# A change to a kernel

A Trainium2 kernel in raw Bass. Each change is traced through the code before it is run; then its result is given, and at the end why.

## The inputs

From the reference program:

~~~python
kernel_name = 'mk_conv_attn_hybrid_d4_conv_nhwc256_r2_5c16b1'
~~~

The reference program's inputs, by name, type and shape:

~~~text
x: float32 [1, 32, 32, 128]
L0_conv_qkv_w: float32 [384, 128]
L0_conv_qkv_b: float32 [384]
L0_conv_proj_w: float32 [128, 128]
L0_conv_proj_b: float32 [128]
L0_conv_rpb: float32 [8, 13, 13]
L1_conv_wq_proj: float32 [128, 128]
L1_conv_bq_proj: float32 [128]
L1_conv_wk_proj: float32 [128, 128]
L1_conv_bk_proj: float32 [128]
L1_conv_wv_proj: float32 [128, 128]
L1_conv_bv_proj: float32 [128]
L1_conv_wq_a: float32 [128, 128]
L1_conv_bq_a: float32 [128]
L1_conv_wk_a: float32 [128, 128]
L1_conv_bk_a: float32 [128]
L1_conv_wv_a: float32 [128, 128]
L1_conv_bv_a: float32 [128]
L1_conv_wo_a: float32 [128, 128]
L1_conv_bo_a: float32 [128]
L1_conv_conv_w: float32 [5, 5, 128, 128]
L1_conv_conv_b: float32 [128]
L1_conv_ln1_g: float32 [128]
L1_conv_ln1_b: float32 [128]
L1_conv_ln2_g: float32 [128]
L1_conv_ln2_b: float32 [128]
L2_attn_Wqkv: float32 [128, 384]
L2_attn_Wproj: float32 [128, 128]
L2_attn_bproj: float32 [128]
L2_ffn_Wr: float32 [128, 8]
L2_ffn_br: float32 [8]
L2_ffn_ln_g: float32 [8, 128]
L2_ffn_ln_b: float32 [8, 128]
L2_ffn_W1: float32 [8, 128, 512]
L2_ffn_b1: float32 [8, 512]
L2_ffn_W2: float32 [8, 512, 128]
L2_ffn_b2: float32 [8, 128]
L3_attn_W_q: float32 [128, 64]
L3_attn_W_k: float32 [128, 64]
L3_attn_W_v: float32 [128, 64]
L3_attn_W_o: float32 [64, 128]
L3_attn_b_o: float32 [128]
L3_ffn_gate_w: float32 [128, 8]
L3_ffn_gate_b: float32 [8]
L3_ffn_w1: float32 [8, 128, 512]
L3_ffn_b1: float32 [8, 512]
L3_ffn_w2: float32 [8, 512, 128]
L3_ffn_b2: float32 [8, 128]
~~~

## The kernel

This version passes the check below. Parts that the changes do not touch are left out, as marked.

~~~python
from contextlib import ExitStack
import concourse.bass as bass
from concourse import mybir
P = 128
IMG = 32
T = IMG * IMG // P
N = T * P
HALF = 512
F32 = mybir.dt.float32
F32R = mybir.dt.float32r
U32 = mybir.dt.uint32
U8 = mybir.dt.uint8
ALU = mybir.AluOpType
ACT = mybir.ActivationFunctionType
AX = mybir.AxisListType
NEG = -1.0e30
FMAX = 3.4028234e38
NH8, HD8 = 8, 16
NH4, HD4 = 4, 32
KW = 7
REL = 2 * KW - 1
ROWS = P // IMG
LR = 3 * ROWS
KV = 4
HEADS = T * NH8
N0_EXP, N0_T, N0_V = 8, 12, 14
N1_EXP, N1_T, N1_V = 2, 5, 7
O_COPY, O_TURN, O_NORM, O_BACK, O_TURNED, O_PROJECT, O_ADD = 8, 9, 10, 11, 12, 13, 14
N0_ACT, N1_ACT = 4, 2
RADIUS = 32
U = 64
E = 8
FH = 512
FC = FH // P
CAP = 160
VEC = {}
# ... lines 37 to 41 left out
NVEC = sum(c for _, c in VEC.values())
ROWVEC = ["L0_conv_v_b", "L1_conv_bv_a", "L1_conv_bo_a", "L1_conv_ln1_g", "L1_conv_ln1_b", "L1_conv_ln2_g",
          "L1_conv_ln2_b", "L2_attn_bproj", "L3_attn_b_o"]
NROW = len(ROWVEC) * P + 2 * E
KINDS = {
# ... lines 47 to 89 left out
PLACE = {name: (kind, sum(c for _, c in names[:i])) for kind, names in KINDS.items() for i, (name, _) in enumerate(names)}
class Chain:
    def __init__(self, eng, sem):
        self.eng, self.sem, self.n = eng, sem, 0
    def __call__(self, ins):
        self.n += 1
        ins.then_inc(self.sem, 1)
        self.eng.wait_ge(self.sem, self.n)
def build(nc, A, out):
    with ExitStack() as ctx:
        def sb(name, shape, dt=F32):
            return ctx.enter_context(nc.sbuf_tensor(name, shape, dt))
        sems = {}
        def S(name):
            name = PLACE.get(name, (name, 0))[0]
            if name not in sems:
                sems[name] = ctx.enter_context(nc.semaphore(name))
            return sems[name]
        def at(name, k):
            return S(name), PLACE.get(name, (name, 0))[1] + k
        ps = ctx.enter_context(nc.psum_tensor("ps", [P, 8, HALF], F32))
        ident = sb("ident", [P, P])
        ones = sb("ones", [P, P])
# ... lines 113 to 140 left out
        arena = sb("arena", [P, 9216])
# ... lines 142 to 159 left out
        VW = NH8 * (HD8 + 1) + 15
        vaug = sb("vaug", [P, T, VW])
        vfil = tabs[:, 5 * N:5 * N + 2 * KV * VW].rearrange("p (b r c) -> p b r c", b=2, r=KV)
# ... lines 163 to 166 left out
        kfil = kr[:, :, :].rearrange("p a n -> p (a n)").rearrange("p (b g n) -> p b g n", b=2, g=4)
        kst = arena[:, 8 * HALF:8 * HALF + 4 * N].rearrange("p (g n) -> p g n", g=4)
# ... lines 169 to 173 left out
        pT = sb("pT", [P, 8, HALF])
# ... lines 175 to 189 left out
        topi = sb("topi", [T, 8], U32)
# ... lines 191 to 201 left out
        def row(name):
            k = ROWVEC.index(name) * P
            return rows[:, k:k + P]
        def col(name, i=0):
            k = VEC[name][0] + i
            return vcols[:, k:k + 1]
        def halves(t):
            return t[:, 0:HALF], t[:, HALF:N]
        def n0_lo(t):
            return max(t - 1, 0)
        def n0_hi(t):
            return min(t + 2, T)
        def n0_w(m):
            return P * (n0_hi(m // NH8) - n0_lo(m // NH8))
        def arena_s(t):
            return arena[:, 3072 * (t % 3):3072 * (t % 3) + 3072].rearrange("p (h k) -> p h k", h=NH8)
        def hid(e):
            return arena[:, 4096 * (e % 2):4096 * (e % 2) + 4096].rearrange("p (c n) -> p c n", c=FC)
        def by_act(m, every):
            return m % every == every - 1
        def copied(eng, name, m, every):
            if by_act(m, every):
                eng.wait_ge(*at(f"{name}_pta", (m + 1) // every))
            else:
                eng.wait_ge(*at(f"{name}_ptd", m + 1 - (m + 1) // every))
# ... lines 227 to 252 left out
        def _(pool):
            link = Chain(pool, S("pool_chain"))
            def select(ap, pattern, base, mult, op=ALU.is_ge, fill=0.0):
                return pool.affine_select(out=ap, in_=ap, pattern=pattern, base=base, channel_multiplier=mult,
                                          compare_op=op, fill=fill)
            link(pool.memset(ident[:, :], 0.0))
            select(ident[:, :], [[-1, P]], 0, 1, ALU.not_equal, 1.0).then_inc(S("ident_ready"), 1)
            pool.wait_ge(*at("ident_ready", 1))
            link(pool.memset(shift[:, :, :], 0.0))
            link(select(shift[0:REL, :, :], [[-1, IMG], [1, IMG]], -(KW - 1), 1, ALU.not_equal, 1.0))
            lo, hi = IMG - KW, KW
            link(select(shift[32:33, 0:lo, :], [[1, lo], [-1, IMG]], KW // 2, 0, ALU.is_ge, NEG))
            link(select(shift[32:33, hi:IMG, :], [[-1, IMG - hi], [1, IMG]], KW // 2 - hi, 0, ALU.is_ge, NEG))
            pool.memset(rpbT[:, :, :], 0.0).then_inc(S("rpb_zero"), 1)
            pool.wait_ge(*at("rpb_zero", 1))
            pool.memset(rpbT[32:33, :, :], 1.0).then_inc(S("shift_ready"), 1)
            pool.wait_ge(*at("shift_ready", 1))
            link(pool.memset(gavg[:, :], 0.25))
            g = gavg[:, :].rearrange("p (g i) -> p g i", i=4)
            link(select(g, [[-4, P // 4], [0, 4]], 0, 1))
            select(g, [[4, P // 4], [0, 4]], 3, -1).then_inc(S("gavg_ready"), 1)
            pool.wait_ge(*at("gavg_ready", 1))
            link(pool.memset(nhalf[:, :], -0.5))
            link(pool.memset(rmask[:, :, :], NEG))
            for r in range(ROWS):
                link(pool.memset(rmask[32 * r:32 * r + 32, 0, r + 1:r + 1 + KW], 0.0))
            link(pool.memset(rmask[:, 1, ROWS:ROWS + KW], 0.0))
            pool.memset(rmask[:, 2, 1:1 + KW], 0.0).then_inc(S("rmask_ready"), 1)
            pool.wait_ge(*at("rmask_ready", 1))
            def root(i, src, dst, n):
                pool.wait_ge(*at("var_ready", i + 1))
                pool.tensor_tensor(dst, src, nhalf[:, 0:n], ALU.pow).then_inc(S("root_ready"), 1)
                pool.wait_ge(*at("root_ready", i + 1))
            link(pool.memset(neglo[:, :], 0.0))
            for q in (1, 3):
                link(pool.memset(neglo[32 * q:32 * q + 32, 0:1], -1.0))
            pool.memset(neglo[64:128, 1:2], -1.0).then_inc(S("neglo_ready"), 1)
            pool.wait_ge(*at("neglo_ready", 1))
            def round_parts(name):
                for u in range(16):
                    pool.wait_ge(*at(f"{name}_xq" if u % 2 else f"{name}_xk", u // 2 + 1))
                    pool.tensor_copy(pT[:, 4 + u % 4, :].bitcast(F32R), pT[:, u % 4, :]).then_inc(S(f"{name}_xh"), 1)
                    pool.wait_ge(*at(f"{name}_xh", u + 1))
            root(0, gv[:, :], grs[:, :], 1)
            link(pool.memset(mask2[:, :], 1.0))
            for q in range(4):
                m = mask2[32 * q:32 * q + 32, :]
                link(select(m, [[-HD8, 2]], 0, 1))
                link(select(m, [[HD8, 2]], HD8 - 1, -1))
            link(pool.memset(mask4[:, :], 1.0))
            link(select(mask4[:, :], [[-HD4, NH4]], 0, 1))
            link(select(mask4[:, :], [[HD4, NH4]], HD4 - 1, -1))
            pool.memset(vaug[:, :, :], 1.0).then_inc(S("ones_cols"), 1)
            pool.wait_ge(*at("ones_cols", 1))
            def small_consts():
                link(pool.memset(ones[:, :], 1.0))
                link(pool.memset(upper[:, :], 1.0))
                link(select(upper[:, :], [[1, P]], 0, -1))
                link(pool.memset(band[:, :], 0.0))
                link(select(band[:, :], [[-1, P]], 0, 1, ALU.is_ge, NEG))
                link(select(band[:, :], [[1, P]], RADIUS, -1, ALU.is_ge, NEG))
                link(pool.memset(tril8[:, :, :], 1.0))
                link(select(tril8[:, :, :], [[1, E], [-1, E]], -1, 0))
                for i, v in enumerate((0.0, 10000.0, -10000.0)):
                    link(pool.memset(fills[:, i, :], v))
            def split_stacks(name):
                for t in range(T):
                    if t == 0:
                        pool.wait_ge(*at(f"{name}_st", 16))
                    if t >= 2:
                        pool.wait_ge(*at(f"{name}_s", NH8 * (t - 1)))
                    if name == "n1":
                        for j in range(KV):
                            r = pool.value_load(topi[t:t + 1, j:j + 1], min_val=0, max_val=T - 1)
                            pool.tensor_copy(kfil[:, t % 2, :, P * j:P * j + P],
                                             kst[:, :, bass.ds(r * P, P)]).then_inc(S("k_gathered"), 1)
                            pool.wait_ge(*at("k_gathered", KV * t + j + 1))
                            if t >= 2:
                                pool.wait_ge(*at("n1_pv", 2 * (t - 1)))
                            pool.tensor_copy(vfil[:, t % 2, j, :],
                                             vaug[:, bass.ds(r, 1), :]).then_inc(S("v_gathered"), 1)
                            pool.wait_ge(*at("v_gathered", KV * t + j + 1))
                    pool.tensor_tensor(qr[:, t % 2, :, :].rearrange("p (g a) n -> p g a n", a=2),
                                       qst[:, :, P * t:P * t + P].unsqueeze(2).broadcast_to([P, 4, 2, P]),
                                       mask2[:, :].unsqueeze(1).unsqueeze(3).broadcast_to([P, 4, 2, P]),
                                       ALU.mult).then_inc(S(f"{name}_qm"), 1)
                    pool.wait_ge(*at(f"{name}_qm", t + 1))
            def split_heads(name, src, mask, nh, scores, tiles=T):
                for t in range(tiles):
                    if t == 0:
                        for i in (0, 1):
                            pool.wait_ge(*at(f"{name}_q", i + 1))
                    if t >= 2:
                        pool.wait_ge(*at(scores, nh * (t - 1)))
                    pool.tensor_tensor(qm[:, t % 2, 0:nh, :],
                                       src[:, P * t:P * t + P].unsqueeze(1).broadcast_to([P, nh, P]),
                                       mask[:, :].unsqueeze(2).broadcast_to([P, nh, P]),
                                       ALU.mult).then_inc(S(f"{name}_qm"), 1)
                    pool.wait_ge(*at(f"{name}_qm", t + 1))
            round_parts("n0")
            small_consts()
            split_stacks("n0")
            pool.wait_ge(*at("n0_sr", HEADS))
            pool.memset(kvpad[:, :, :], 0.0).then_inc(S("kvpad_zero"), 1)
            pool.memset(vaug1[:, :, U:U + 1], 1.0).then_inc(S("ones_cols"), 1)
            root(1, gv[:, :], grs[:, :], 1)
            pool.wait_ge(*at("l1_kp", 2))
            pool.wait_ge(*at("l1_vp", 2))
            pool.wait_ge(*at("kvpad_zero", 1))
            for i in range(2):
                pool.tensor_tensor(kvpad[:, 2 + 16 * i:18 + 16 * i, 2:2 + IMG],
                                   halves(bT)[i].rearrange("p (r w) -> p r w", w=IMG),
                                   halves(cT)[i].rearrange("p (r w) -> p r w", w=IMG),
                                   ALU.add).then_inc(S("kvpad_ready"), 1)
            round_parts("n1")
            pool.wait_ge(*at("topi_ready", 1))
            pool.wait_ge(*at("l1_v", 2))
            pool.wait_ge(*at("conv_ps", 2))
            split_stacks("n1")
            pool.memset(vaug4[:, :, :, HD4:HD4 + 1], 1.0).then_inc(S("ones_cols"), 1)
            pool.wait_ge(*at("ones_cols", 3))
            root(2, ve[:, :], rstd[:, :], T)
            root(3, ve[:, :], rstd[:, :], T)
            root(4, ve[:, :], rstd[:, :], T)
            for t in range(0, T, 4):
                v = aK[:, t:t + 4, :]
                pool.wait_ge(*at("na_norm", t + 4))
                pool.tensor_tensor(v, v, row("L2_attn_bproj").unsqueeze(1).broadcast_to([P, 4, P]),
                                   ALU.add).then_inc(S("xb2_ready"), 1)
            split_heads("n2", aT, mask4, NH4, "n2_s")
            root(5, ve[:, :], rstd[:, :], T)
            root(6, ve[:, :], rstd[:, :], T)
            for e in range(E):
                dst = (bT, cT)[e % 2]
                if e == 0:
                    pool.wait_ge(*at("m2_xT", 2))
                if e >= 2:
                    pool.wait_ge(*at("m2_fc1", 8 * (e - 1)))
                pool.tensor_scalar(dst[:, :], nT[:, :], col("L2_ffn_ln_g", e), col("L2_ffn_ln_b", e),
                                   ALU.mult, ALU.add).then_inc(S("m2_xe"), 1)
            root(7, ve[:, :], rstd[:, :], T)
            for t in range(0, T, 4):
                v = aK[:, t:t + 4, :]
                pool.wait_ge(*at("nc_norm", t + 4))
                link(pool.tensor_tensor(v, v, row("L3_attn_b_o").unsqueeze(1).broadcast_to([P, 4, P]), ALU.add))
                pool.tensor_tensor(v, v, bK[:, t:t + 4, :], ALU.add).then_inc(S("xb3_ready"), 1)
            root(8, ve[:, :], rstd[:, :], T)
        @block.scalar
        def _(act):
            def evac2(dst, banks, ready, done, bias=None):
                for i in range(2):
                    act.wait_ge(*at(ready, i + 1))
                    if bias is None:
                        ins = act.activation(halves(dst)[i], ps[:, banks[i], :], ACT.Copy)
                    else:
                        ins = act.activation(halves(dst)[i], ps[:, banks[i], :], ACT.Identity, bias=bias)
                    ins.then_inc(S(done), 1)
            def stack_keys(name):
                for k in range(8):
                    u = 2 * k
                    act.wait_ge(*at(f"{name}_st_ps", u + 1))
                    if u >= 4:
                        act.wait_ge(*at(f"{name}_st", u - 3))
                    act.activation(pT[:, u % 4, :], ps[:, u % 4, :], ACT.Identity,
                                   bias=col(f"{name}_k_b", k // 2)).then_inc(S(f"{name}_xk"), 1)
            act.wait_ge(*at("first_in", 16))
            stack_keys("n0")
            def evac_pT(name, m, w):
                act.wait_ge(*at(f"{name}_pt", m + 1))
                if m >= 8:
                    act.wait_ge(*at(f"{name}_pv", (m - 8) // 4 + 1))
                act.activation(pT[:, m % 8, 0:w], ps[:, 4 + m % 2, 0:w], ACT.Copy).then_inc(S(f"{name}_pta"), 1)
            def o_copy(name, t, bank, rows=P):
                act.wait_ge(*at(f"{name}_ot", t + 1))
                act.activation(oT[0:rows, P * t:P * t + P], ps[0:rows, bank, 0:P], ACT.Copy).then_inc(S(f"{name}_oT"), 1)
            def output_steps(name, s):
                t, r = divmod(s - O_COPY, NH8)
                if r == 0 and 0 <= t < T:
                    act.wait_ge(*at(f"{name}_pv", 2 * t + 2))
                    act.activation(vsb[:, :, :], ps[:, 6 + t % 2, 0:2 * P].rearrange("p (a n) -> p a n", a=2),
                                   ACT.Copy).then_inc(S(f"{name}_vc"), 1)
                t, r = divmod(s - O_TURNED, NH8)
                if r == 0 and 0 <= t < T:
                    o_copy(name, t, 6 + t % 2)
            for s in range(HEADS + N0_V + 17):
# ... lines 438 to 462 left out
                output_steps("n1", s - N1_V)
# ... lines 464 to 496 left out
            for s in range(T + 4):
# ... lines 498 to 504 left out
                if 0 <= t < T:
                    act.wait_ge(*at("n3_pt", 2 * t + 2))
                    if t >= 2:
                        act.wait_ge(*at("n3_pv", t - 1))
                    act.activation(pT[:, 2 * (t % 2) + 1, :], ps[:, 3, :], ACT.Copy).then_inc(S("n3_pta"), 1)
                if s >= 4:
                    o_copy("n3", s - 4, 4 + (s - 4) % 2, U)
# ... lines 512 to 514 left out
        def _(pe):
            def mm(dst, lhsT, rhs, start=True, stop=True):
                return pe.matmul(dst, lhsT, rhs, start=start, stop=stop, skip_group_check=True)
            def turn4(bank, srcs, cols=P, rows=P):
                for j, src in enumerate(srcs):
                    ins = pe.transpose(ps[0:rows, bank, cols * j:cols * j + cols], src, ident[0:cols, 0:cols])
                return ins
            def product(ready, banks, w, src, rows=P):
                for i in range(2):
                    mm(ps[0:rows, banks[i], :], w, halves(src)[i]).then_inc(S(ready), 1)
            def values(ready, banks, src, w, n):
                for t in range(T):
                    ins = mm(ps[:, banks[t // 4], n * (t % 4):n * (t % 4) + n], src[:, P * t:P * t + P], w)
                    if t % 4 == 3:
                        ins.then_inc(S(ready), 1)
            def tokens_to_channels(ready, banks, src, norm):
                for i in range(2):
                    pe.wait_ge(*at(norm, 4 * i + 4))
                    turn4(banks[i], [src[:, 4 * i + j, :] for j in range(4)]).then_inc(S(ready), 1)
            def bias_columns(part):
                if part == 0:
                    pe.wait_ge(*at("shift_ready", 1))
                    pe.wait_ge(*at("rpb_in", 16))
                if part:
                    pe.wait_ge(*at("tab_ready", 3))
                for jj in range(16):
                    for r in range(ROWS):
                        ins = mm(ps[32 * r:32 * r + 32, 4 + jj // 4, 128 * (jj % 4):128 * (jj % 4) + NH8 * LR],
                                 shift[:, 16 * part + jj, :], rpbT[:, :, 3 - r:3 - r + LR])
                ins.then_inc(S("bias_ps"), 1)
            bias_columns(0)
            def group_average(i, bank):
                if i == 0:
                    pe.wait_ge(*at("gavg_ready", 1))
                pe.wait_ge(*at("gn_stats", i + 1))
                mm(ps[:, bank, 0:2], gavg[:, :], ge[:, :]).then_inc(S("gn_avg"), 1)
# ... lines 551 to 554 left out
            def stack_products(name, k_src, k_w, q_src, q_w):
                for u in range(16):
                    w, src = (q_w, q_src) if u % 2 else (k_w, k_src)
                    g, i = divmod(u // 2, 2)
                    if u >= 4:
                        pe.wait_ge(*at(f"{name}_xq" if u % 2 else f"{name}_xk", (u - 4) // 2 + 1))
                    for q in range(4):
                        ins = mm(ps[32 * q:32 * q + 32, u % 4, :], w[:, 32 * g:32 * g + 32], halves(src)[i])
                    ins.then_inc(S(f"{name}_st_ps"), 1)
            stack_products("n0", nT, w0[:, 1, :], nT, w0[:, 0, :])
            pe.wait_ge(*at("n0_xk", 8))
            pe.wait_ge(*at("n0_xq", 8))
            values("n0_v_ps", (0, 1), nT, w0[:, 2, :], P)
            bias_columns(1)
            pe.wait_ge(*at("n0_st", 16))
            pe.wait_ge(*at("n0_v", 2))
            pe.wait_ge(*at("tab_ready", 6))
            pe.wait_ge(*at("ones_cols", 1))
            def attention(name, scores, s_free, t_lag, v_lag, srcs, values_of, every, project):
                for s in range(HEADS + v_lag + 17):
                    t, r = divmod(s - v_lag - O_TURN, NH8)
                    if r == 0 and 0 <= t < T:
                        pe.wait_ge(*at(f"{name}_vc", t + 1))
                        for i in range(2):
                            ins = pe.transpose(ps[:, 6 + t % 2, P * i:P * i + P], vsb[:, i, :], ident[:, :])
                        ins.then_inc(S(f"{name}_vt"), 1)
                    t, r = divmod(s - v_lag - O_PROJECT, NH8)
                    if r == 0 and 0 <= t < T:
                        pe.wait_ge(*at(f"{name}_oT", t + 1))
                        project(t, ps[:, 6 + t % 2, 0:P]).then_inc(S(f"{name}_proj"), 1)
                    t, r = divmod(s - v_lag - O_BACK, NH8)
                    if r == 0 and 0 <= t < T:
                        pe.wait_ge(*at(f"{name}_o", t + 1))
                        pe.transpose(ps[:, 6 + t % 2, 0:P], oK[:, t % 2, :], ident[:, :]).then_inc(S(f"{name}_ot"), 1)
                    if s < HEADS:
                        t, h = divmod(s, NH8)
                        if h == 0:
                            pe.wait_ge(*at(f"{name}_qm", t + 1))
                        if s >= 4:
                            pe.wait_ge(*at(s_free, s - 3))
                        scores(t, h, ps[:, s % 4, :]).then_inc(S(f"{name}_s"), 1)
                    m = s - t_lag
                    if 0 <= m < HEADS:
                        pe.wait_ge(*at(f"{name}_p", m + 1))
                        if m >= 2:
                            copied(pe, name, m - 2, every)
                        turn4(4 + m % 2, srcs(m)).then_inc(S(f"{name}_pt"), 1)
                    m = s - v_lag
                    if 0 <= m < HEADS and m % 4 == 3:
                        t, h = divmod(m - 3, NH8)
                        for i in range(4):
                            copied(pe, name, m - 3 + i, every)
                        if h == 0 and t >= 2:
                            pe.wait_ge(*at(f"{name}_add", t - 1))
                        vs = values_of(t)
                        for j, v in enumerate(vs):
                            for i in range(4):
                                k = (HD8 + 1) * (h + i)
                                ins = mm(ps[32 * i:32 * i + 32, 6 + t % 2, P * (h // 4):P * (h // 4) + P], v[:, k:k + 32],
                                         pT[:, (m - 3 + i) % 8, P * j:P * j + P], start=j == 0, stop=j == len(vs) - 1)
                        ins.then_inc(S(f"{name}_pv"), 1)
            def n0_scores(t, h, bank):
                return mm(bank[:, 0:P * (n0_hi(t) - n0_lo(t))], qr[:, t % 2, h, :], kr[:, h // 2, P * n0_lo(t):P * n0_hi(t)])
            attention("n0", n0_scores, "n0_sr", N0_T, N0_V,
                      lambda m: [arena_s(m // NH8)[:, m % NH8, P * j:P * j + P] for j in range(n0_w(m) // P)],
                      lambda t: [vaug[:, k, :] for k in range(n0_lo(t), n0_hi(t))], N0_ACT,
                      lambda t, bank: mm(bank, w0[:, 3, :], oT[:, P * t:P * t + P]))
            group_average(1, 2)
            pe.wait_ge(*at("w1_in", 16))
            pe.wait_ge(*at("g1_norm", 2))
            product("l1_qp_ps", (0, 1), w1[:, 0, :], nT)
            pe.wait_ge(*at("gn_read", 2))
            product("l1_kp_ps", (2, 3), w1[:, 1, :], nT)
            product("l1_vp_ps", (4, 5), w1[:, 2, :], nT)
            pe.wait_ge(*at("l1_qp", 2))
            pe.wait_ge(*at("l1_kp", 2))
            stack_products("n1", bT, w1[:, 4, :], aT, w1[:, 3, :])
            pe.wait_ge(*at("loc_ready", 1))
            pe.wait_ge(*at("l1_vp", 2))
            mm(ps[0:T, 6, 0:T], loc[:, 0, :], loc[:, 1, :]).then_inc(S("sloc_ps"), 1)
            pe.wait_ge(*at("n1_xk", 8))
            pe.wait_ge(*at("n1_xq", 8))
            values("l1_v_ps", (0, 1), cT, w1[:, 5, :], P)
            pe.wait_ge(*at("l1_v", 2))
            for i in range(2):
# ... lines 640 to 644 left out
            for i in range(2):
                for k in range(25):
                    dy, dx = divmod(k, 5)
                    ins = mm(ps[:, 4 + i, :], convw[:, k, :], kvpad[:, 16 * i + dy:16 * i + dy + 16, dx:dx + IMG],
                             start=k == 0, stop=k == 24)
                ins.then_inc(S("conv_ps"), 1)
            pe.wait_ge(*at("topi_ready", 1))
            for i in range(2):
                pe.wait_ge(*at("gT_ready", i + 1))
# ... lines 654 to 657 left out
            def n1_scores(t, h, bank):
                return mm(bank, qr[:, t % 2, h, :], kfil[:, t % 2, h // 2, :])
            attention("n1", n1_scores, "n1_p", N1_T, N1_V,
                      lambda m: [pS8[:, m % 8, P * j:P * j + P] for j in range(KV)], lambda t: [vfil[:, t % 2, j, :] for j in range(KV)], N1_ACT,
                      lambda t, bank: mm(bank, oT[:, P * t:P * t + P], w1[:, 6, :]))
            tokens_to_channels("na_tps", (0, 1), bK, "na_norm")
# ... lines 664 to 671 left out
            for s in range(T + 5):
# ... lines 673 to 700 left out
                if 0 <= t < T:
# ... lines 702 to 704 left out
                    mm(ps[:, 7, 0:P], oT[:, P * t:P * t + P], w2p[:, :]).then_inc(S("n2_proj"), 1)
            def router(pre, k, bank, src):
                for t in range(T):
                    ins = mm(ps[:, bank, E * t:E * t + E], src[:, P * t:P * t + P], rout[:, k, :])
                ins.then_inc(S(f"{pre}_lg_ps"), 1)
# ... lines 710 to 757 left out
            def m2_w(e, second):
                pe.wait_ge(*at("fw_in", 32))
# ... lines 760 to 814 left out
            def m3_w(e, second):
                pe.wait_ge(*at("fv_in", 2 * 16 * E))
            experts("m3", lambda e: nT, lambda e: None, m3_w)
        @block.vector
        def _(dve):
            link = Chain(dve, S("dve_chain"))
            normed = [0]
            def group_norm(i, bank, norm):
# ... lines 823 to 827 left out
                dve.scalar_tensor_tensor(ge[:, 1:2], mv[:, 0, 0:1], mv[:, 0, 0:1], mv[:, 0, 1:2],
                                         ALU.mult, ALU.add).then_inc(S("gn_stats"), 1)
                dve.wait_ge(*at("gn_avg", i + 1))
                dve.tensor_copy(gm[:, :], ps[:, bank, 0:2]).then_inc(S("gn_read"), 1)
                dve.wait_ge(*at("gn_read", i + 1))
                link(dve.scalar_tensor_tensor(gv[:, :], gm[:, 0:1], gm[:, 0:1], gm[:, 1:2], ALU.mult, ALU.subtract))
                dve.tensor_scalar(gv[:, :], gv[:, :], -1.0, 1e-5, ALU.mult, ALU.add).then_inc(S("var_ready"), 1)
                normed[0] += 1
                dve.wait_ge(*at("root_ready", normed[0]))
                for k in range(2):
                    dve.tensor_scalar(halves(nT)[k], halves(xT)[k], gm[:, 0:1], grs[:, :],
                                      ALU.subtract, ALU.mult).then_inc(S(norm), 1)
            def token_stats(src, norm):
                for t in range(T):
                    dve.bn_stats(st[:, t, :], src[:, t, :]).then_inc(S(norm + "_st"), 1)
                for t in range(T):
                    dve.wait_ge(*at(norm + "_st", t + 1))
                    dve.bn_aggr(mv[:, t, :], st[:, t, :]).then_inc(S(norm + "_mv"), 1)
                dve.wait_ge(*at(norm + "_mv", T))
                dve.tensor_scalar(ve[:, :], mv[:, :, 1], 1e-5, None, ALU.add).then_inc(S("var_ready"), 1)
            def root_of_variance():
                normed[0] += 1
                dve.wait_ge(*at("root_ready", normed[0]))
            def layer_norm(src, dst, norm):
                token_stats(src, norm)
                root_of_variance()
                for t in range(T):
                    dve.tensor_scalar(dst[:, t, :], src[:, t, :], mv[:, t, 0:1], rstd[:, t:t + 1],
                                      ALU.subtract, ALU.mult).then_inc(S(norm), 1)
            dve.wait_ge(*at("x_in", 16))
            group_norm(0, 3, "g0_norm")
            dve.wait_ge(*at("rmask_ready", 1))
            def bias_tables(part):
                dve.wait_ge(*at("bias_ps", part + 1))
                x = ps[:, 4:8, :].rearrange("p b (q c) -> p (b q) c", c=128)[:, :, 0:NH8 * LR]
                x = x.rearrange("p j (h l) -> p h l j", l=LR)
                for k, (tab, l0, l1) in enumerate(((tab_i, 0, LR), (tab_t, ROWS, LR), (tab_b, 0, 8))):
                    for h in range(0, NH8, 4):
                        ins = dve.tensor_tensor(
                            tab[:, h:h + 4, :, 16 * part:16 * part + 16], x[:, h:h + 4, l0:l1, :],
                            rmask[:, k, l0:l1].unsqueeze(1).unsqueeze(3).broadcast_to([P, 4, l1 - l0, 16]), ALU.add)
                    ins.then_inc(S("tab_ready"), 1)
            bias_tables(0)
            def stack_queries(name):
                for u in range(16 + 3):
                    if u < 16 and u % 2:
# ... lines 874 to 876 left out
                        dve.tensor_scalar(pT[:, u % 4, :], ps[:, u % 4, :], col(f"{name}_q_b", u // 4), HD8 ** -0.5,
                                          ALU.add, ALU.mult).then_inc(S(f"{name}_xq"), 1)
                    v = u - 3
                    if v >= 0:
                        g, i = divmod(v // 2, 2)
                        dst = qst if v % 2 else kr if name == "n0" else kst
                        dve.wait_ge(*at(f"{name}_xh", v + 1))
                        dve.scalar_tensor_tensor(dst[:, g, HALF * i:HALF * i + HALF], pT[:, 4 + v % 4, :],
                                                 neglo[:, 1 - v % 2:2 - v % 2], pT[:, v % 4, :],
                                                 ALU.mult, ALU.add).then_inc(S(f"{name}_st"), 1)
            dve.wait_ge(*at("first_in", 16))
            dve.wait_ge(*at("neglo_ready", 1))
            stack_queries("n0")
            def evac_values(ready, done, banks, dst, bias=None):
                for i in range(2):
                    dve.wait_ge(*at(ready, i + 1))
                    d = dst(i)
                    w = d.shape[1] * d.shape[2] * d.shape[3]
                    src = ps[:, banks[i], 0:w].rearrange("p (t h d) -> p t h d", t=4, h=d.shape[2])
                    if bias is None:
                        ins = dve.tensor_copy(d, src)
                    else:
                        ins = dve.tensor_tensor(d, src, bias.rearrange("p (h d) -> p h d", d=HD8).unsqueeze(1)
                                                .broadcast_to(list(d.shape)), ALU.add)
                    ins.then_inc(S(done), 1)
            dve.wait_ge(*at("row_in", 16))
            def vaug_heads(i):
                v = vaug[:, 4 * i:4 * i + 4, 0:NH8 * (HD8 + 1)]
                return v.rearrange("p t (h d) -> p t h d", h=NH8)[:, :, :, 0:HD8]
            dve.wait_ge(*at("ones_cols", 1))
            evac_values("n0_v_ps", "n0_v", (0, 1), vaug_heads, row("L0_conv_v_b"))
            bias_tables(1)
            def evac_pT(name, m, w):
                dve.wait_ge(*at(f"{name}_pt", m + 1))
                if m >= 8:
                    dve.wait_ge(*at(f"{name}_pv", (m - 8) // 4 + 1))
                dve.tensor_copy(pT[:, m % 8, 0:w], ps[:, 4 + m % 2, 0:w]).then_inc(S(f"{name}_ptd"), 1)
            def normalise(name, t, bank, nh, hd, step=None):
                step = step or hd + 1
                o = ps[:, bank, 0:nh * step].rearrange("p (h d) -> p h d", h=nh)
                if t >= 2:
                    dve.wait_ge(*at(f"{name}_ot", t - 1))
                link(dve.reciprocal(rs[:, t % 2, 0:nh], o[:, :, hd]))
                dve.tensor_tensor(oK[:, t % 2, 0:nh * hd].rearrange("p (h d) -> p h d", h=nh), o[:, :, 0:hd],
                                  rs[:, t % 2, 0:nh].unsqueeze(2).broadcast_to([P, nh, hd]),
                                  ALU.mult).then_inc(S(f"{name}_o"), 1)
            dve.wait_ge(*at("tab_ready", 6))
            for s in range(HEADS + N0_V + 17):
                t, r = divmod(s - N0_V - O_ADD, NH8)
                if r == 0 and 0 <= t < T:
                    dve.wait_ge(*at("n0_proj", t + 1))
                    v = xT[:, P * t:P * t + P]
                    dve.scalar_tensor_tensor(v, ps[:, 6 + t % 2, 0:P], col("L0_conv_proj_b"), v,
                                             ALU.add, ALU.add).then_inc(S("n0_add"), 1)
                t, r = divmod(s - N0_V - O_NORM, NH8)
                if r == 0 and 0 <= t < T:
                    dve.wait_ge(*at("n0_vt", t + 1))
                    normalise("n0", t, 6 + t % 2, NH8, HD8, 32)
                if s < HEADS:
                    t, h = divmod(s, NH8)
                    w = n0_w(s)
                    tab = tab_t if t == 0 else tab_b if t == T - 1 else tab_i
                    dve.wait_ge(*at("n0_s", s + 1))
                    if t >= 3 and h == 0:
                        dve.wait_ge(*at("n0_pt", NH8 * (t - 2)))
                    if t >= 2 and h == 0:
                        dve.wait_ge(*at("n0_nmx", t - 1))
                    dve.tensor_tensor_reduce(arena_s(t)[:, h, 0:w], ps[:, s % 4, 0:w],
                                             tab[:, h, :, :].rearrange("p l j -> p (l j)"), 1.0, -FMAX,
                                             ALU.add, ALU.max, mx[:, t % 2, h:h + 1]).then_inc(S("n0_sr"), 1)
                    if h == NH8 - 1:
                        dve.wait_ge(*at("n0_sr", s + 1))
                        dve.tensor_scalar(nmx[:, t, :], mx[:, t % 2, :], -1.0, None, ALU.mult).then_inc(S("n0_nmx"), 1)
                m = s - N0_T
                if 0 <= m < HEADS and not by_act(m, N0_ACT):
                    evac_pT("n0", m, n0_w(m))
            dve.wait_ge(*at("n0_add", T))
            group_norm(1, 2, "g1_norm")
            for i in range(2):
                dve.wait_ge(*at("l1_kp_ps", i + 1))
                dve.tensor_scalar(halves(bT)[i], ps[:, 2 + i, :], col("L1_conv_bk_proj"), None, ALU.add).then_inc(S("l1_kp"), 1)
            dve.wait_ge(*at("l1_qp", 2))
            dve.wait_ge(*at("l1_kp", 2))
            for i, src in enumerate((aT, bT)):
                dve.tensor_reduce(loc[:, i, :], src[:, :].rearrange("p (t n) -> p t n", t=T), AX.X,
                                  ALU.add).then_inc(S("loc_sum"), 1)
            dve.wait_ge(*at("loc_sum", 2))
            dve.tensor_scalar(loc[:, :, :], loc[:, :, :], 1.0 / P, None, ALU.mult).then_inc(S("loc_ready"), 1)
            stack_queries("n1")
            evac_values("l1_v_ps", "l1_v", (0, 1), vaug_heads, row("L1_conv_bv_a"))
            dve.wait_ge(*at("sloc_ps", 1))
            link(dve.tensor_copy(sloc[:, :], ps[0:T, 6, 0:T]))
            link(dve.max(top8[:, :], sloc[:, :]))
            dve.max_index(topi[:, :], top8[:, :], sloc[:, :]).then_inc(S("topi_ready"), 1)
            for ready, done, bank, dst, bias in (("x1t_ps", "x1_tok", 0, aK, "L1_conv_ln2_b"),
                                                 ("n1t_ps", "n1_tok", 2, bK, "L1_conv_bo_a"),
                                                 ("gt_ps", "g_tok", 6, cK, "L1_conv_ln1_b")):
                for i in range(2):
                    dve.wait_ge(*at(ready, i + 1))
                    dve.tensor_tensor(dst[:, 4 * i:4 * i + 4, :], ps[:, bank + i, :].rearrange("p (t c) -> p t c", t=4),
                                      row(bias).unsqueeze(1).broadcast_to([P, 4, P]), ALU.add).then_inc(S(done), 1)
            for s in range(HEADS + N1_V + 17):
                t, r = divmod(s - N1_V - O_ADD, NH8)
                if r == 0 and 0 <= t < T:
                    dve.wait_ge(*at("n1_proj", t + 1))
                    dve.tensor_tensor(bK[:, t, :], ps[:, 6 + t % 2, 0:P], bK[:, t, :], ALU.add).then_inc(S("n1_add"), 1)
                t, r = divmod(s - N1_V - O_NORM, NH8)
                if r == 0 and 0 <= t < T:
                    dve.wait_ge(*at("n1_vt", t + 1))
                    normalise("n1", t, 6 + t % 2, NH8, HD8, 32)
                if s < HEADS and s % 2 == 1:
                    dve.wait_ge(*at("n1_s", s + 1))
                    k = s // 2
                    if k >= 16:
                        dve.wait_ge(*at("n1_p", 2 * (k - 15)))
                    b = (s - 1) % 4
                    dve.tensor_reduce(nmx[:, k % 16, 0:2], ps[:, b:b + 2, :], AX.X, ALU.max,
                                      negate=True).then_inc(S("n1_nmx"), 1)
                m = s - N1_T
                if 0 <= m < HEADS and not by_act(m, N1_ACT):
                    evac_pT("n1", m, HALF)
            dve.wait_ge(*at("n1_add", T))
            def gained_norm(src, row_name, plus, dst, norm):
                token_stats(src, norm)
                for t in range(T):
                    dve.scalar_tensor_tensor(src[:, t, :], src[:, t, :], mv[:, t, 0:1], row(row_name),
                                             ALU.subtract, ALU.mult).then_inc(S(norm + "_gain"), 1)
                root_of_variance()
                for t in range(T):
                    dve.wait_ge(*at(norm + "_gain", t + 1))
                    dve.scalar_tensor_tensor(dst[:, t, :], src[:, t, :], rstd[:, t:t + 1], plus[:, t, :],
                                             ALU.mult, ALU.add).then_inc(S(norm), 1)
            gained_norm(bK, "L1_conv_ln1_g", cK, cK, "ln1_norm")
            dve.wait_ge(*at("ln1_norm", T))
# ... lines 1011 to 1013 left out
            for i in range(2):
                dve.wait_ge(*at("n2_q_ps", i + 1))
                dve.tensor_scalar(halves(aT)[i], ps[:, 2 + i, :], HD4 ** -0.5, None, ALU.mult).then_inc(S("n2_q"), 1)
            dve.wait_ge(*at("ones_cols", 3))
            evac_values("n2_v_ps", "n2_v", (6, 7), lambda i: vaug4[:, 4 * i:4 * i + 4, :, 0:HD4])
            dve.wait_ge(*at("xb2_ready", 2))
            for s in range(T + 5):
                if s < T:
# ... lines 1022 to 1025 left out
                    dve.tensor_tensor(v, ps[:, s % 2, :].rearrange("p (h k) -> p h k", h=NH4),
                                      band[:, :].unsqueeze(1).broadcast_to([P, NH4, P]), ALU.add).then_inc(S("n2_sr"), 1)
                    dve.wait_ge(*at("n2_sr", s + 1))
                    dve.tensor_reduce(nmx[:, s, 0:NH4], v, AX.X, ALU.max, negate=True).then_inc(S("n2_nmx"), 1)
                t = s - 1
                if 0 <= t < T:
                    dve.wait_ge(*at("n2_pt", t + 1))
                    if t >= 4:
                        dve.wait_ge(*at("n2_pv", t - 3))
                    dve.tensor_copy(pT[:, t % 4, :], ps[:, 2 + t % 2, :]).then_inc(S("n2_ptd"), 1)
                t = s - 2
                if 0 <= t < T:
# ... lines 1038 to 1040 left out
                if 0 <= t < T:
                    dve.wait_ge(*at("n2_proj", t + 1))
                    dve.tensor_tensor(aK[:, t, :], ps[:, 7, 0:P], aK[:, t, :], ALU.add).then_inc(S("n2_add"), 1)
            dve.wait_ge(*at("n2_add", T))
            def over_experts(v):
                return v.unsqueeze(2).broadcast_to([P, T, E])
# ... lines 1047 to 1063 left out
            def accumulate(pre, acc):
                for e in range(E):
                    for t in range(T):
                        if t % 4 == 0:
                            dve.wait_ge(*at(f"{pre}_fc2", 2 * e + t // 4 + 1))
                        if e:
                            dve.wait_ge(*at(f"{pre}_acc", T * (e - 1) + t + 1))
                        dve.scalar_tensor_tensor(acc[:, t, :], ps[:, 4 + 2 * (e % 2) + t // 4, P * (t % 4):P * (t % 4) + P],
                                                 cw[:, t, e:e + 1], acc[:, t, :],
                                                 ALU.mult, ALU.add).then_inc(S(f"{pre}_acc"), 1)
            layer_norm(aK, bK, "nb_norm")
            dve.wait_ge(*at("nb_norm", T))
# ... lines 1076 to 1080 left out
            link(dve.reciprocal(rsm[:, :], sm[:, :]))
            dve.tensor_tensor(cw[:, :, :], ex[:, :, :], over_experts(rsm[:, :]), ALU.mult).then_inc(S("m2_cw"), 1)
            for i in range(2):
                dve.wait_ge(*at("m2_b2_ps", i + 1))
                v = aK[:, 4 * i:4 * i + 4, :]
                dve.tensor_tensor(v, ps[:, 6 + i, :].rearrange("p (t c) -> p t c", t=4), v, ALU.add).then_inc(S("m2_b2"), 1)
            dve.wait_ge(*at("m2_b2", 2))
            accumulate("m2", aK)
            dve.wait_ge(*at("m2_acc", T * E))
            layer_norm(aK, bK, "nc_norm")
            for i in range(2):
                dve.wait_ge(*at("n3_q_ps", i + 1))
                dve.tensor_scalar(aT[0:U, HALF * i:HALF * i + HALF], ps[0:U, 2 + i, :], U ** -0.5, None,
                                  ALU.mult).then_inc(S("n3_q"), 1)
            evac_values("n3_v_ps", "n3_v", (6, 7), lambda i: vaug1[:, 4 * i:4 * i + 4, 0:U].unsqueeze(2))
            dve.wait_ge(*at("xb3_ready", 2))
            for s in range(T + 5):
# ... lines 1098 to 1101 left out
                if 0 <= t < T:
                    dve.wait_ge(*at("n3_pt", 2 * t + 1))
                    if t >= 2:
                        dve.wait_ge(*at("n3_pv", t - 1))
                    dve.tensor_copy(pT[:, 2 * (t % 2), :], ps[:, 2, :]).then_inc(S("n3_ptd"), 1)
                t = s - 2
                if 0 <= t < T:
# ... lines 1109 to 1111 left out
                if 0 <= t < T:
                    dve.wait_ge(*at("n3_proj", t + 1))
                    dve.tensor_tensor(aK[:, t, :], ps[:, 6 + t % 2, 0:P], aK[:, t, :], ALU.add).then_inc(S("n3_add"), 1)
            dve.wait_ge(*at("n3_add", T))
            layer_norm(aK, bK, "nd_norm")
# ... lines 1117 to 1125 left out
            dve.scalar_tensor_tensor(cw[:, :, :], ps[:, 3, 0:T * E].rearrange("p (t e) -> p t e", e=E), float(CAP) + 0.5,
                                     ex[:, :, :], ALU.is_lt, ALU.mult).then_inc(S("m3_cw"), 1)
            dve.wait_ge(*at("m3_cw", 1))
            dve.engine_nop().then_inc(S("m3_pos_read"), 1)
# ... lines 1130 to 1135 left out
            for t in range(T):
# ... lines 1137 to 1143 left out
                link(dve.copy_predicated(y, nanm[:, t, :], fills[:, 2, :]))
                dve.tensor_tensor(aK[:, t, :], aK[:, t, :], y, ALU.add).then_inc(S("y_ready"), 1)
def kernel(**inputs):
    import numpy as _np
# ... lines 1148 to 1150 left out
    def experts_first(w):
        return w.transpose(1, 0, 2)
    def experts_second(w):
        return w.reshape(E, FC, P, P).transpose(2, 0, 1, 3)
    def stacked(b):
        return _np.tile(b.reshape(4, 32), (1, 4)).reshape(4 * P)
# ... lines 1157 to 1178 left out
    for name, v in laid.items():
        v = _np.ascontiguousarray(v)
        arrays[f"in_{name}_dram"] = v
        args[name] = nc.dram_tensor(f"in_{name}_dram", v.shape, mybir.dt.from_np(v.dtype), kind="ExternalInput").ap()
    out = nc.dram_tensor("out_0_dram", (1, IMG, IMG, P), F32, kind="ExternalOutput").ap()
# ... lines 1184 to 1187 left out
~~~

## The check

Each version is built for the chip and then run in the instruction-level simulator with its race detector on. The run must end, and the outputs must be finite and agree with the reference within bounds. A version can fail by a data race, a semaphore race, a deadlock, NaN or inf, wrong values, a read of memory that it has not written, or a refusal by the build. The simulator fills memory that was never written with NaN and refuses most reads of bytes that still belong to an earlier tile. The race detector takes semaphore waits and drains, with what follows from them, as order. Queue order serves between TensorE's matmuls and transposes, except in the row-tile case below; on another engine it does not order a compute instruction's write after an earlier compute instruction's read, whatever the distance. It also counts as data races, when nothing orders them, two engines on one PSUM bank and 32-partition quadrant, reads included; two matmuls from different row tiles of one tiling mode into one bank and quadrant; and two Pool instructions in which different Q7 cores both read or both write the same 16 partitions, the cores being counted from each operand's start partition. A wait on an engine's compute instruction covers its earlier compute instructions. Most reads of SBUF or PSUM bytes last written under another tensor's name are refused, padding included.

## Change 1, to the kernel above

~~~diff
--- before.py
+++ after.py
@@ -288,10 +288,12 @@
                 link(pool.memset(neglo[32 * q:32 * q + 32, 0:1], -1.0))
             pool.memset(neglo[64:128, 1:2], -1.0).then_inc(S("neglo_ready"), 1)
             pool.wait_ge(*at("neglo_ready", 1))
+            def copy(dst, src):
+                return pool.tensor_scalar(dst, src, 1.0, 0.0, ALU.mult, ALU.add)
             def round_parts(name):
                 for u in range(16):
                     pool.wait_ge(*at(f"{name}_xq" if u % 2 else f"{name}_xk", u // 2 + 1))
-                    pool.tensor_copy(pT[:, 4 + u % 4, :].bitcast(F32R), pT[:, u % 4, :]).then_inc(S(f"{name}_xh"), 1)
+                    copy(pT[:, 4 + u % 4, :].bitcast(F32R), pT[:, u % 4, :]).then_inc(S(f"{name}_xh"), 1)
                     pool.wait_ge(*at(f"{name}_xh", u + 1))
             root(0, gv[:, :], grs[:, :], 1)
             link(pool.memset(mask2[:, :], 1.0))
@@ -321,22 +323,20 @@
                         pool.wait_ge(*at(f"{name}_st", 16))
                     if t >= 2:
                         pool.wait_ge(*at(f"{name}_s", NH8 * (t - 1)))
-                    if name == "n1":
-                        for j in range(KV):
-                            r = pool.value_load(topi[t:t + 1, j:j + 1], min_val=0, max_val=T - 1)
-                            pool.tensor_copy(kfil[:, t % 2, :, P * j:P * j + P],
-                                             kst[:, :, bass.ds(r * P, P)]).then_inc(S("k_gathered"), 1)
-                            pool.wait_ge(*at("k_gathered", KV * t + j + 1))
-                            if t >= 2:
-                                pool.wait_ge(*at("n1_pv", 2 * (t - 1)))
-                            pool.tensor_copy(vfil[:, t % 2, j, :],
-                                             vaug[:, bass.ds(r, 1), :]).then_inc(S("v_gathered"), 1)
-                            pool.wait_ge(*at("v_gathered", KV * t + j + 1))
                     pool.tensor_tensor(qr[:, t % 2, :, :].rearrange("p (g a) n -> p g a n", a=2),
                                        qst[:, :, P * t:P * t + P].unsqueeze(2).broadcast_to([P, 4, 2, P]),
                                        mask2[:, :].unsqueeze(1).unsqueeze(3).broadcast_to([P, 4, 2, P]),
                                        ALU.mult).then_inc(S(f"{name}_qm"), 1)
                     pool.wait_ge(*at(f"{name}_qm", t + 1))
+                    if name == "n1":
+                        if t >= 2:
+                            pool.wait_ge(*at("n1_pv", 2 * (t - 1)))
+                        for j in range(KV):
+                            r = pool.value_load(topi[t:t + 1, j:j + 1], min_val=0, max_val=T - 1)
+                            pool.tensor_tensor(vfil[:, t % 2, j:j + 1, :], vaug[:, bass.ds(r, 1), :],
+                                               ones[:, 0:1].unsqueeze(2).broadcast_to([P, 1, VW]),
+                                               ALU.mult).then_inc(S("v_gathered"), 1)
+                            pool.wait_ge(*at("v_gathered", KV * t + j + 1))
             def split_heads(name, src, mask, nh, scores, tiles=T):
                 for t in range(tiles):
                     if t == 0:
@@ -369,6 +369,7 @@
             pool.wait_ge(*at("l1_v", 2))
             pool.wait_ge(*at("conv_ps", 2))
             split_stacks("n1")
+            pool.wait_ge(*at("k_gathered", KV * T))
             pool.memset(vaug4[:, :, :, HD4:HD4 + 1], 1.0).then_inc(S("ones_cols"), 1)
             pool.wait_ge(*at("ones_cols", 3))
             root(2, ve[:, :], rstd[:, :], T)
@@ -590,6 +591,8 @@
                         t, h = divmod(s, NH8)
                         if h == 0:
                             pe.wait_ge(*at(f"{name}_qm", t + 1))
+                            if name == "n1":
+                                pe.wait_ge(*at("k_gathered", KV * (t + 1)))
                         if s >= 4:
                             pe.wait_ge(*at(s_free, s - 3))
                         scores(t, h, ps[:, s % 4, :]).then_inc(S(f"{name}_s"), 1)
@@ -606,6 +609,8 @@
                             copied(pe, name, m - 3 + i, every)
                         if h == 0 and t >= 2:
                             pe.wait_ge(*at(f"{name}_add", t - 1))
+                        if h == 0 and name == "n1":
+                            pe.wait_ge(*at("v_gathered", KV * (t + 1)))
                         vs = values_of(t)
                         for j, v in enumerate(vs):
                             for i in range(4):
@@ -968,6 +973,7 @@
             link(dve.tensor_copy(sloc[:, :], ps[0:T, 6, 0:T]))
             link(dve.max(top8[:, :], sloc[:, :]))
             dve.max_index(topi[:, :], top8[:, :], sloc[:, :]).then_inc(S("topi_ready"), 1)
+            dve.wait_ge(*at("topi_ready", 1))
             for ready, done, bank, dst, bias in (("x1t_ps", "x1_tok", 0, aK, "L1_conv_ln2_b"),
                                                  ("n1t_ps", "n1_tok", 2, bK, "L1_conv_bo_a"),
                                                  ("gt_ps", "g_tok", 6, cK, "L1_conv_ln1_b")):
@@ -975,7 +981,18 @@
                     dve.wait_ge(*at(ready, i + 1))
                     dve.tensor_tensor(dst[:, 4 * i:4 * i + 4, :], ps[:, bank + i, :].rearrange("p (t c) -> p t c", t=4),
                                       row(bias).unsqueeze(1).broadcast_to([P, 4, P]), ALU.add).then_inc(S(done), 1)
+            def gather_keys(t, j):
+                if t >= 2:
+                    dve.wait_ge(*at("n1_s", NH8 * (t - 1)))
+                r = dve.value_load(topi[t:t + 1, j:j + 1], min_val=0, max_val=T - 1)
+                dve.tensor_copy(kfil[:, t % 2, :, P * j:P * j + P],
+                                kst[:, :, bass.ds(r * P, P)]).then_inc(S("k_gathered"), 1)
+            for j in range(KV):
+                gather_keys(0, j)
             for s in range(HEADS + N1_V + 17):
+                t, r = divmod(s + NH8 - 2, NH8)
+                if r < KV and 0 < t < T:
+                    gather_keys(t, r)
                 t, r = divmod(s - N1_V - O_ADD, NH8)
                 if r == 0 and 0 <= t < T:
                     dve.wait_ge(*at("n1_proj", t + 1))
~~~

### Trace

1. The hunks, in order.
- Pool: new helper `copy`, a `tensor_scalar` by 1.0 plus 0.0. `round_parts` uses it, pT slots 0-3 to 4-7 as F32R, semaphore `_xh`.
- Pool `split_stacks`: the key gather leaves. The value gather moves behind the `qm` multiply and becomes a `tensor_tensor` of `vaug` with a broadcast of `ones`, into `vfil`.
- Pool: a wait for `k_gathered` 32 before the `vaug4` memset.
- PE `attention`: for n1, a wait for `k_gathered` 4(t+1) before a tile's first score and for `v_gathered` 4(t+1) before its first value product.
- DVE: a wait on `topi_ready`, then `gather_keys`, 4 copies before the loop and 4 per tile inside it, `kst` to `kfil`.

2. Is `copy` legal and equal? The operands are SBUF, and Pool has no PSUM operand here. x*1.0+0.0 keeps every finite value except the sign of zero. The F32R output rounds by its dtype as the copy's output did. `round_parts` still waits for `_xk`/`_xq` before and `_xh` u+1 after, so the reader `scalar_tensor_tensor` on DVE still sees `_xh` v+1. This closes on its own waits.

3. Is `ones` written before its new reader? `small_consts()` runs `link(pool.memset(ones[:, :], 1.0))` before `split_stacks("n0")`, and `link` waits for completion. `ones[:, 0:1].unsqueeze(2)` is [128,1,1], broadcast to [128,1,151]: VW = 8*17+15 = 151. Output `vfil[:, t % 2, j:j + 1, :]` is [128,1,151], and `vaug[:, bass.ds(r, 1), :]` is [128,1,151]. The shapes agree. The 15 padding columns of `vaug` hold 1.0 from the full memset, and DVE's `l1_v` writes come before Pool's `l1_v` 2 wait. Multiplying by 1.0 leaves the data alone.

4. Reuse of `vfil` slots. At t=0 and 1 there is no wait beyond those in front of `split_stacks("n1")`, namely `topi_ready`, `l1_v`, `conv_ps` 2, as before. At t=2 Pool waits for `n1_pv` 2, the second value product of tile 0. At t=7 it waits for 12, tile 5's last. The wait now stands once ahead of the j loop, and nothing in the loop needs it repeated. On the reading side, PE used to rely on `n1_qm` following the gather. Now qm comes first, so that cover is gone. The new `pe.wait_ge(*at("v_gathered", KV * (t + 1)))` at h==0 replaces it, and h=4 of the same tile follows in PE's stream.

5. Could Pool and PE block each other? Pool at tile t needs `n1_s` 8(t-1), then issues qm t+1, then needs `n1_pv` 2(t-1). That second product is m=8(t-2)+7, PE step s=8t-2 with N1_V=7. PE reaches it with qm only through tile t-1. PE needs `v_gathered` for tile t at m=8t+3, step 8t+10, and qm for tile t+1 at step 8t+8. For t=2: Pool waits on PE step 14, PE wants qm 4 at step 24 and v 12 at step 26. No cycle.

6. Does DVE read `kst` too early? `stack_queries("n1")` writes `kst` on DVE itself, and the Vector engine page says a same-engine read after write is not safe without a semaphore. The old Pool gather had `n1_st` 16. DVE has no such wait at the gather, but after the stacks it runs `link(dve.tensor_copy(sloc...))`, `link(dve.max(...))` and then waits for `topi_ready` 1. Those are completion waits on later DVE instructions, and the check lets them cover the earlier ones. The 16 `_st` writes are ordered.

7. `topi` itself: `max_index` writes it on DVE, and `value_load` on DVE reads it. The added `dve.wait_ge(*at("topi_ready", 1))` stands between. Indices r are 0..7, so r*128+128 is at most 1024, inside `kst`'s N.

8. First writes to `kfil`, which views `kr`. The n0 scores read `kr` on PE, and DVE waited for `n0_add` 8 long before, which follows every n0 score. Pool also had `conv_ps` 2 ahead of its gather; does DVE need it? The buffer aliases are left out. DVE waits for `x1t_ps`, `n1t_ps` and `gt_ps` 2 before `gather_keys(0, j)`. The increment of `gt_ps` is in left-out PE lines. The printed `gT_ready` wait, which stands after the convolutions, points to them, so that wait would cover the convolutions too, since matmuls complete in program order.

9. Reuse of `kfil` slots. In the loop, `divmod(s + 6, 8)`: s=2..5 give t=1, r=0..3; s=10..13 give t=2; s=50..53 give t=7. For t=2 the copy waits for `n1_s` 8, all tile 0 scores; for t=7, `n1_s` 48, all of tile 5. A slot is rewritten only after its readers. Its previous DVE write is ordered too, because those scores came after PE's `k_gathered` wait.

10. Does PE see full keys? At s=0 it waits for 4, at s=16 for 12, at s=56 for 32. DVE makes 4 per tile, 32 in all, in tile order. All increments come from DVE, so each value has one meaning. The `PLACE` grouping of `k_gathered` with other names is left out and cannot be checked.

11. Deadlock between PE and DVE. DVE at s=10 waits for `n1_s` 8, while at s=9 it already waited for 10. Its steps through 13 need at most `n1_s` 14, `n1_pt` m+1 for m=s-5, and older products. PE first wants tile 2's keys at step 16. Tile 7: DVE issues by step 53, PE asks at step 56. Tile 0's copies precede the loop and need only `gt_ps`, which PE issues before attention. No cycle forms.

12. Later reuse of `kst`. DVE, ACT and PE work in the arena after n1 follows `n1_add` 8, a DVE completion wait that covers the gathers. Pool could pass earlier, since qm no longer implies the key reads are done. Its next write is the `vaug4` memset, and `k_gathered` 32 stands before it. The last `vaug` reads are closed by `v_gathered` 32.

13. Other rules: `gather_keys` has one SBUF input, and the printed DVE compute instructions all start their SBUF inputs at partition 0, so the two-quadrant hang does not apply. No PSUM access is added, and no space grows.

14. Weighing: the riskiest new access is DVE's dynamic read of `kst` and write of `kfil`. The `topi_ready` wait closes the read, and `n1_s` 8(t-1) with PE's `k_gathered` 4(t+1) closes the write. What remains is the unseen semaphore grouping and the aliases. The forecast is that the version passes.

Verdict before the run: it passes the check (chance of passing: 86 in 100).

### Result

The version passed the check.

## Why change 1 passed

A near version failed with a data race:

~~~text
RaceCondition: Single-core race (core 0)
WRITE(arena) without proper synchronization with prior op READ(arena) which is DVE instruction #402, but this WRITE is only synchronized with DVE instructions through #400.
Prior Instruction I-6804 : DVE TensorCopy out=[dt.float32r@kr_set+2432:[[4096, 128], [512, 4], [1, 128]]] in=[dt.float32@arena_set:R[DVE_tmp_6811][[9216, 128], [1024, 4], [1, 128]]]  update:S[k_gathered]++1
Current Instruction I-931 :  PL Memset wait:S[v_gathered]>=32 out=[dt.float32@arena_set+4128:[[9216, 128], [33, 32]]] mode=Const constant=1065353216  update:S[ones_cols]++1
~~~

From that version to this one:

~~~diff
--- before.py
+++ after.py
@@ -370,4 +370,5 @@
             pool.wait_ge(*at("conv_ps", 2))
             split_stacks("n1")
+            pool.wait_ge(*at("k_gathered", KV * T))
             pool.memset(vaug4[:, :, :, HD4:HD4 + 1], 1.0).then_inc(S("ones_cols"), 1)
             pool.wait_ge(*at("ones_cols", 3))
~~~

The easiest break is the handover of the arena after the key gather. `kst` is `arena[:, 8 * HALF:8 * HALF + 4 * N]`, so it starts at element 4096. The near version's Pool memset of `vaug4` writes from `arena_set+4128`, step 33, count 32, inside those bytes. Formerly Pool gathered the keys itself and waited on `k_gathered` each time. Change 1 moves the reads to DVE, so Pool's own `v_gathered` 32 says nothing about them.

Pool's last indirect tie to DVE is `n1_pv` 12 at t=7. PE issues that product at its step 54, which rests on DVE work up to about s=51, while the tile 7 gathers are issued at s=50 to 53. The message fits: the memset is ordered after DVE #400, and the read is #402 (I-6804), likely one of the last two gathers.

`pool.wait_ge(*at("k_gathered", KV * T))` waits for 32 = 4*8, all the gathers, and is the only line that differs. The deciding rule is the message's: a write needs synchronization with the prior read. The GPSIMD and Vector queues are independent, as the architecture page of the Trainium skill states for engines. PE's own `k_gathered` and `v_gathered` waits protect `kfil` and `vfil`; no run removes them (not run).

On a chip. No chip run of this version is shown, and a pass in the simulator leaves that open.

The trace in hindsight. The forecast was right, and step 12 decided it: it named the `vaug4` memset as Pool's next write, which is the write in the message, and the `k_gathered` 32 wait in front of it, which is the line that the near version lacks. No step that bears on the verdict is proved false. Step 4 is inexact: at t=0 Pool also waits for `n1_st` 16 inside `split_stacks`, which only adds order. The recount agrees: 8t-2 gives 14 at t=2, the gathers of tiles 1, 2 and 7 start at s=2, 10 and 50, and the counts end at 32. Step 14 ranked the gather's own reads and writes as riskiest and left out the arena handover that the near version broke. Step 8 rested on left-out lines for `gt_ps` and the aliases, and step 10 left the `PLACE` grouping open; the pass settles both for the checker. The message also confirms that `kfil` lies in `kr`.

To carry over. When a read of a shared buffer moves to another engine, find the old engine's next write to those bytes and check that it waits for the last of the moved reads, since its own later semaphores may not cover them.
